# A change to a kernel

A Trainium2 kernel in Tile. Each change is traced through the code before it is run; then its result is given, and at the end why.

## The inputs

From the reference program:

~~~python
kernel_name = 'mk_recurrent_d4_jaxref_r8_efa8a8'
~~~

The reference program's inputs, by name, type and shape:

~~~text
L0_attn_x: float32 [2, 512, 256]
L0_attn_w_qkv: float32 [256, 6144]
L0_attn_w_o: float32 [2048, 256]
L0_ffn_gate_w: float32 [256, 8]
L0_ffn_w1: float32 [8, 256, 1024]
L0_ffn_b1: float32 [8, 1024]
L0_ffn_w2: float32 [8, 1024, 256]
L0_ffn_b2: float32 [8, 256]
L0_ffn_wd: float32 [8, 256, 32]
L0_ffn_wu: float32 [8, 32, 256]
L0_ffn_sw1: float32 [256, 1024]
L0_ffn_sb1: float32 [1024]
L0_ffn_sw2: float32 [1024, 256]
L0_ffn_sb2: float32 [256]
L0_ffn_swd: float32 [256, 32]
L0_ffn_swu: float32 [32, 256]
L1_attn_time_first: float32 [256]
L1_attn_time_mix_k: float32 [1, 1, 256]
L1_attn_time_mix_v: float32 [1, 1, 256]
L1_attn_time_mix_r: float32 [1, 1, 256]
L1_attn_xx: float32 [1, 1, 256]
L1_attn_aa: float32 [1, 1, 256]
L1_attn_bb: float32 [1, 1, 256]
L1_attn_pp: float32 [1, 1, 256]
L1_attn_w_key: float32 [256, 256]
L1_attn_w_value: float32 [256, 256]
L1_attn_w_rec: float32 [256, 256]
L1_attn_w_out: float32 [256, 256]
L1_ffn_weight: float32 [256, 256]
L1_ffn_scale_weight: float32 [256]
L1_ffn_bias: float32 [256]
L2_attn_w_qkv: float32 [256, 768]
L2_attn_w_dense: float32 [256, 256]
L2_ffn_Wg: float32 [8, 256, 256]
L2_ffn_Wu: float32 [8, 256, 256]
L2_ffn_Wd: float32 [8, 256, 256]
L2_ffn_Wr: float32 [256, 8]
L2_ffn_temperature: float32 [1]
L3_attn_wq: float32 [256, 256]
L3_attn_wk: float32 [256, 256]
L3_attn_wv: float32 [256, 256]
L3_attn_wo: float32 [256, 256]
L3_attn_lq1: float32 [32]
L3_attn_lk1: float32 [32]
L3_attn_lq2: float32 [32]
L3_attn_lk2: float32 [32]
L3_ffn_W1: float32 [1024, 256]
L3_ffn_W2: float32 [256, 1024]
L3_ffn_W3: float32 [1024, 256]
~~~

## The kernel

This version passes the check below. Parts that the changes do not touch are left out, as marked.

~~~python
import math
from contextlib import contextmanager
import numpy as np
import concourse.bass as bass
import concourse.tile as tile
from concourse import mybir
from concourse._compat import with_exitstack
F32 = mybir.dt.float32
FR = mybir.dt.float32r
BF = mybir.dt.bfloat16
I32 = mybir.dt.int32
U32 = mybir.dt.uint32
AF = mybir.ActivationFunctionType
ALU = mybir.AluOpType
AX = mybir.AxisListType.X
PSUM = bass.MemoryType.PSUM
DRAM = bass.MemoryType.DRAM
T, D, NT = 1024, 256, 8
E, CAP, SLOT = 8, 160, 320
DUMP = E * SLOT
WG = 1024
NWP = 9
def f32(ap):
    return ap.bitcast(F32)
def cols(a, n=128):
    return slice(a, a + n)
def bc(ap, n):
    return ap.unsqueeze(2).to_broadcast([ap.shape[0], ap.shape[1], n])
class Net:
    def __init__(self, ctx, tc, A, out):
        self.tc, self.nc, self.A, self.out = tc, tc.nc, A, out
        pool = lambda name, bufs, **kw: ctx.enter_context(tc.tile_pool(name=name, bufs=bufs, **kw))
        self.cp = pool("const", 1)
        self.wp = pool("w", NWP)
        self.sp = pool("small", 2)
        self.kp = pool("keep", 4)
        self.dp = pool("scr", 1, space=DRAM)
    def keep(self, tag, dt=F32):
        return self.kp.tile([128, 512], dt, tag=tag, bufs={"gt": 2, "h": 2, "hh": 3, "hl": 3}.get(tag, 4), name=tag)
    @contextmanager
    def psum(self, name, **tags):
        with self.tc.tile_pool(name=name, bufs=1, space=PSUM, reuse_waits="tile") as p:
            self.psp, self.tags = p, tags
            yield
    def pool(self, name, bufs=2):
        return self.tc.tile_pool(name=name, bufs=bufs, reuse_waits="tile")
    def bank(self, tag="mm"):
        k, n = self.tags[tag]
        shape = [128, 512] if k == 1 else [128, k, 512]
        return self.psp.tile(shape, F32, tag=tag, bufs=n, name=tag)
    def setup(self):
        nc, cp, A = self.nc, self.cp, self.A
        xt = cp.tile([128, NT, D], F32, name="x")
        self.x = [xt[:, i] for i in range(NT)]
        src = A["x"].rearrange("(n p) d -> p n d", p=128)
        c = cp.tile([128, CST_N], F32, name="cst")
        self.c = {k: c[:, a:b] for k, (a, b) in CST.items()}
        v = cp.tile([128, VEC_N], F32, name="vec")
        self.v = {k: v[:, a:b] for k, (a, b) in VEC.items()}
        nc.sync.dma_start(out=xt[:, 0:2], in_=src[:, 0:2])
        nc.scalar.dma_start(out=xt[:, 2:4], in_=src[:, 2:4])
        nc.sync.dma_start(out=xt[:, 4:8], in_=src[:, 4:8])
        nc.scalar.dma_start(out=c, in_=A["cst"])
        self.ident = self.c["ident"]
        self.ones = self.c["ones"]
        self.onesr = cp.tile([128, 128], FR, name="onesr")
        nc.vector.tensor_scalar(self.onesr, self.ones, 1.0, None, ALU.mult)
        self.xh = [[cp.tile([128, 512], FR, name=f"xh{h}{c}") for c in range(2)] for h in range(2)]
        self.xl = [[cp.tile([128, 512], FR, name=f"xl{h}{c}") for c in range(2)] for h in range(2)]
        self.late = lambda: nc.sync.dma_start(out=v, in_=A["vec"])
    def split_sb(self, src, hi, lo, eng):
        nc = self.nc
        if eng[0] == "p":
            nc.gpsimd.tensor_scalar(hi, src, 1.0, 0.0, ALU.mult, ALU.add)
        elif eng[0] == "v":
            nc.vector.tensor_scalar(hi, src, 1.0, None, ALU.mult)
        else:
            nc.scalar.activation(hi, src, AF.Identity)
        e = nc.gpsimd if eng[1] == "p" else nc.vector
        e.tensor_tensor(lo, src, f32(hi), ALU.subtract)
    def split_ps(self, ps, hi, lo, scale=None):
        nc = self.nc
        if scale is None:
            nc.scalar.activation(hi, ps, AF.Identity)
            nc.vector.tensor_tensor(lo, ps, f32(hi), ALU.subtract)
        else:
            nc.scalar.activation(hi, ps, AF.Identity, scale=scale)
            nc.vector.scalar_tensor_tensor(lo, ps, scale, f32(hi), ALU.mult, ALU.subtract)
    def raw_w(self, src, n, pool=None):
        raw = (pool or self.wp).tile([128, WG], F32, tag="raw", bufs=3 if pool else 2, name="raw")
        self.nc.sync.dma_start(out=raw[:, :n], in_=src)
        return raw
    def pair_w(self):
        return self.wp.tile([128, WG], FR, tag="wh", name="wh"), self.wp.tile([128, WG], FR, tag="wl", name="wl")
    def split_w(self, raw, n, eng):
        hi, lo = self.pair_w()
        for i, a in enumerate(range(0, n, 512)):
            b = min(n, a + 512) if n - a - 512 > 128 else n
            if b <= a:
                break
            self.split_sb(raw[:, a:b], hi[:, a:b], lo[:, a:b], eng[i % len(eng)])
            if b == n:
                break
        return hi, lo
    def load_w(self, src, n, eng=("av", "ap")):
        return self.split_w(self.raw_w(src, n), n, eng)
    def mm3(self, out, w, x, first=True, last=True):
        mm = self.nc.tensor.matmul
        (wh, wl), (xh, xl) = w, x
        mm(out, wh, xh, start=first, stop=False)
        mm(out, wh, xl, start=False, stop=False)
        mm(out, wl, xh, start=False, stop=last)
    def rsqrt(self, v, scr, n):
        nc = self.nc
        y, t, w = (scr[:, cols(i * n, n)] for i in range(3))
        nc.vector.tensor_scalar(t.bitcast(I32), v.bitcast(I32), 1, None, ALU.arith_shift_right)
        nc.vector.tensor_scalar(w, v, -0.5, None, ALU.mult)
        nc.vector.tensor_scalar(y.bitcast(I32), t.bitcast(I32), -1.0, 1597463007.0, ALU.mult, ALU.add)
        for _ in range(3):
            nc.vector.tensor_tensor(t, y, y, ALU.mult)
            nc.vector.tensor_tensor(t, t, w, ALU.mult)
            nc.vector.scalar_tensor_tensor(y, t, 1.5, y, ALU.add, ALU.mult)
        return y
    def norm(self, halves, xn=None):
        for _ in self.norm_steps(halves, xn):
            pass
    def norm_steps(self, halves, xn=None):
        nc, sp = self.nc, self.sp
        n = 4 * len(halves)
        ids = [4 * h + i for h in halves for i in range(4)]
        st = sp.tile([128, n, 6], F32, tag=f"st{n}", name="st")
        mv = sp.tile([128, n, 2], F32, tag=f"mv{n}", name="mv")
        va = sp.tile([128, 4 * n], F32, tag=f"va{n}", name="va")
        if xn is None:
            t = [self.keep("gt") for _ in range(2)]
            xn = [t[i // 2][:, cols((i % 2) * D, D)] for i in range(4)]
        for k, i in enumerate(ids):
            nc.vector.bn_stats(st[:, k], self.x[i])
            nc.vector.bn_aggr(mv[:, k], st[:, k])
        yield
        nc.vector.tensor_scalar(va[:, 0:n], mv[:, :, 1], 1.0, 1e-5, ALU.mult, ALU.add)
        r = self.rsqrt(va[:, 0:n], va[:, n:], n)
        for k, i in enumerate(ids):
            nc.vector.tensor_scalar(xn[k], self.x[i], mv[:, k, 0:1], r[:, k:k + 1], ALU.subtract, ALU.mult)
        yield
        for a, half in enumerate(halves):
            for cc in range(2):
                p = self.bank()
                for i in range(4):
                    nc.tensor.transpose(p[:, cols(i * 128)], xn[4 * a + i][:, cols(cc * 128)], self.ident)
                self.split_ps(p, self.xh[half][cc], self.xl[half][cc])
                yield
    def xs(self, half, cc, a=0, n=512):
        return self.xh[half][cc][:, cols(a, n)], self.xl[half][cc][:, cols(a, n)]
    def gate(self, g, tag="sT"):
        nc = self.nc
        t = self.keep(tag)
        nc.scalar.activation(t, g, AF.Tanh, scale=0.5)
        nc.vector.scalar_tensor_tensor(t, t, 1.0, g, ALU.add, ALU.mult)
        return t
    def residual(self, half, p):
        nc = self.nc
        for i in range(4):
            t = self.bank()
            for cc in range(2):
                nc.tensor.transpose(t[:, cols(cc * 128)], p[cc][:, cols(i * 128)], self.ident)
            xi = self.x[4 * half + i]
            nc.vector.tensor_tensor(xi, t[:, :D], xi, ALU.add)
            if i % 2:
                yield
    def attn0(self, ap, mid=None):
        nc, A = self.nc, self.A
        sc = 1.0 / math.sqrt(128.0)
        W, acc = {}, {}
        items = [(hg, b, hd) for hg in range(4) for b in range(2) for hd in range(4)]
        st = [dict() for _ in items]
        def w(it, k, cc):
            hg, b, hd = it
            g, h = divmod(hd, 2)
            i, o = divmod(k * 512 + cc * 256 + h * 128, 1024)
            key = (hg, g, i)
            if key not in W:
                W[key] = self.load_w(A["w_a0"][hg * 2 + g, :, cols(i * 1024, 1024)], 1024, ("ap",))
            hi, lo = W[key]
            return hi[:, cols(o)], lo[:, cols(o)]
        def proj(n, k):
            it, d = items[n], st[n]
            p = self.bank()
            for cc in range(2):
                self.mm3(p, w(it, k, cc), self.xs(it[1], cc), cc == 0, cc == 1)
            if k == 2:
                d["v"] = self.keep("big")
                nc.scalar.activation(d["v"], p, AF.Identity)
                return
            th = ap.tile([128, 512], FR, tag=f"h{k}", name=f"h{k}")
            tl = ap.tile([128, 512], FR, tag=f"l{k}", name=f"l{k}")
            self.split_ps(p, th, tl, sc if k == 0 else None)
            d[k] = (th, tl)
        def scores(n, q2):
            d = st[n]
            if q2 == 0:
                d["mx"] = ap.tile([128, 4], F32, tag="mx", bufs=3, name="mx")
                d["ls"] = ap.tile([128, 4], F32, tag="ls", bufs=3, name="ls")
                d["P"] = ap.tile([128, 512], F32, tag="P", name="P")
            P, (qh, ql) = d["P"], d[0]
            s = self.bank("S")
            for i in range(2):
                q = cols((2 * q2 + i) * 128)
                self.mm3(s[:, i], (qh[:, q], ql[:, q]), d[1])
            m, l = (d[k][:, cols(2 * q2, 2)] for k in ("mx", "ls"))
            nc.vector.tensor_reduce(m, s, AX, ALU.max, negate=True)
            es = []
            for i in range(2):
                e = ap.tile([128, 512], F32, tag="e", bufs=4, name="e")
                nc.scalar.activation(e, s[:, i], AF.Exp, bias=m[:, i:i + 1], accum_out=l[:, i:i + 1])
                es.append(e)
            nc.vector.reciprocal(l, l)
            for i in range(2):
                if q2 + i == 0:
                    nc.vector.tensor_scalar(P, es[i], l[:, 0:1], None, ALU.mult)
                else:
                    nc.vector.scalar_tensor_tensor(P, es[i], l[:, i:i + 1], P, ALU.mult, ALU.add)
        def psplit(n):
            d = st[n]
            d["Ps"] = self.keep("hh", FR), self.keep("hl", FR)
            self.split_sb(d["P"], *d["Ps"], "av")
        def colsum(n):
            d = st[n]
            t = self.bank()
            for i in range(2):
                nc.tensor.matmul(t, self.onesr, d["Ps"][i], start=i == 0, stop=i == 1)
            nc.vector.tensor_tensor(d["v"], t, d["v"], ALU.mult)
            d["tv"] = tuple(ap.tile([128, 512], FR, tag=k, name=k) for k in ("tvh", "tvl"))
            self.split_sb(d["v"], *d["tv"], "pp")
        def project_out(n):
            (hg, b, hd), d = items[n], st[n]
            g, h = divmod(hd, 2)
            if hd == 0:
                acc[0] = [self.bank("acc") for _ in range(2)]
            hi, lo = W[(hg, g, 1)]
            for oc in range(2):
                o = 512 + h * 256 + oc * 128
                self.mm3(acc[0][oc], (hi[:, cols(o)], lo[:, cols(o)]), d["tv"], hd == 0, hd == 3)
            if hd == 3:
                for oc in range(2):
                    t = self.sT[b][oc]
                    if hg == 0:
                        nc.scalar.activation(t, acc[0][oc], AF.Identity)
                    else:
                        nc.vector.tensor_tensor(t, acc[0][oc], t, ALU.add)
            st[n].clear()
        N = len(items)
        for k in range(3):
            proj(0, k)
        for n in range(N + 2):
# ... lines 256 to 271 left out
            if n >= 2 and mid is not None:
                next(mid, None)
    def gate_w(self, rp, name):
        raw = rp.tile([128, 256], F32, tag="graw", name="graw")
        self.nc.sync.dma_start(out=raw, in_=self.A[name])
        gh = rp.tile([128, 256], FR, tag="gh", name="gh")
        gl = rp.tile([128, 256], FR, tag="gl", name="gl")
        self.split_sb(raw, gh, gl, "vv")
        return gh, gl
    def logits(self, rp, g, halves):
        nc, n = self.nc, len(halves)
        gh, gl = self.gate_w(rp, g) if isinstance(g, str) else g
        lg = rp.tile([128, 4 * n, 8], F32, tag="lg", name="lg")
        lt = rp.tile([8, 512 * n], F32, tag="lt", name="lt")
        for a, half in enumerate(halves):
            p = self.bank()
            for cc in range(2):
                c = cols(cc * 128)
                self.mm3(p, (gh[:, c], gl[:, c]), self.xs(half, cc), cc == 0, cc == 1)
            nc.scalar.activation(lt[:, cols(a * 512, 512)], p[0:8], AF.Identity)
        tp = self.bank()
# ... lines 293 to 296 left out
    def top1(self, rp, v, oh, m):
        nc = self.nc
        n = v.shape[1]
        cand = rp.tile([128, n, 8], F32, tag="cand", name="cand")
        ci = rp.tile([128, n], F32, tag="ci", name="ci")
        rev = self.c["rev"].rearrange("p (t e) -> p t e", e=8)[:, 0:n]
        nc.vector.tensor_reduce(m, v, AX, ALU.max)
        nc.vector.tensor_tensor(cand, v, bc(m, 8), ALU.is_equal)
        nc.vector.tensor_tensor(cand, cand, rev, ALU.mult)
        nc.vector.tensor_reduce(ci, cand, AX, ALU.max)
        nc.vector.tensor_tensor(oh, rev, bc(ci, 8), ALU.is_equal)
    def route(self, rp, xn):
        nc = self.nc
        t2 = lambda tag: rp.tile([128, 2 * NT], F32, tag=tag, name=tag)
        t4 = lambda tag: rp.tile([128, 2, NT, 8], F32, tag=tag, name=tag)
# ... lines 312 to 316 left out
        m = rp.tile([128, NT], F32, tag="rm", name="rm")
# ... lines 318 to 325 left out
        mk = rp.tile([128, 2, NT], F32, tag="mk", name="mk")
# ... lines 327 to 343 left out
        ps, eb, keep, gi, si = (t2(k) for k in ("psel", "eb", "keep", "gi", "si"))
# ... lines 345 to 350 left out
        self.wk = self.sp.tile([128, 2 * NT], F32, bufs=1, name="wk")
# ... lines 352 to 358 left out
        self.gi = self.sp.tile([128, 2 * NT], U32, bufs=1, name="gidx")
        siu = rp.tile([128, 2 * NT], U32, name="sidx")
# ... lines 361 to 369 left out
    def clear_slots(self, rp):
        nc = self.nc
        self.buf = self.dp.tile([DUMP + 2 * T, D], F32, name="buf")
        self.ybuf = self.dp.tile([DUMP, D], F32, name="ybuf")
        z = rp.tile([128, 512], F32, name="z")
        self.tc.keep_in_program_order(nc.gpsimd.memset(z, 0.0))
        zd = self.buf[0:DUMP].rearrange("(a p r) d -> a p (r d)", p=128, r=2)
        for a in range(10):
            nc.gpsimd.dma_start(out=zd[a], in_=z)
    def hidden(self, c=512):
        return [self.keep(k, dt)[:, :c] for k, dt in (("h", F32), ("hh", FR), ("hl", FR))]
    def ff_weights(self, e, pool, W):
        A = self.A
        src = [(A["w_ff"][e, i], 1024) for i in range(4)]
        src.insert(2, (A["w_fs"][e], 320))
        rp = pool if e < 8 else None
        k = 3 if e < 8 else 2
        raw = [self.raw_w(*src[i], rp) for i in range(k)]
        for i, (_, n) in enumerate(src):
            yield
            if n == 320:
                W[4] = [pool.tile([128, 320], FR, tag=k, bufs=2 if e < 8 else 1, name=k) for k in ("wsh", "wsl")]
                self.split_sb(raw[i][:, :n], *W[4], "vv")
            else:
                W[i - (i > 2)] = self.split_w(raw[i], n, ("av", "ap"))
            if i + k < 5:
                raw.append(self.raw_w(*src[i + k], rp))
    def ff_up(self, e, j, W, X):
        nc = self.nc
        c = SLOT if e < 8 else 512
        p = self.bank()
        r = slice(0, 128 if j < 8 else 32)
        for cc in range(2):
            w, o = (W[cc], cols(j * 128)) if j < 8 else (W[4], cols(cc * 32, 32))
            self.mm3(p[r, :c], (w[0][:, o], w[1][:, o]), X[cc], cc == 0, cc == 1)
        h, hh, hl = self.hidden(c)
        if j < 8:
            b1 = self.v["b1"][:, cols(e * 8 + j, 1)] if e < 8 else self.v["sb1"][:, cols(j, 1)]
            nc.scalar.activation(h[r], p[r, :c], AF.Gelu, bias=b1)
        else:
            nc.scalar.activation(h[r], p[r, :c], AF.Gelu)
        self.split_sb(h[r], hh[r], hl[r], "vv" if e < 8 else "av")
        return hh[r], hl[r], r
    def ff_down(self, e, j, W, H, acc):
        c = SLOT if e < 8 else 512
        hh, hl, r = H
        for oc in range(2):
            w, o = (W[2 + j // 4], (j % 4) * 256 + oc * 128) if j < 8 else (W[4], 64 + oc * 128)
            self.mm3(acc[oc][:, :c], (w[0][r, cols(o)], w[1][r, cols(o)]), (hh, hl), j == 0, j == 8)
    def shared(self, half, W, lag=2):
        nc = self.nc
        X = [self.xs(half, cc) for cc in range(2)]
        H, acc = {}, None
        for n in range(9 + lag):
# ... lines 424 to 429 left out
            yield
        self.shT[half] = [self.keep("big") for _ in range(2)]
        for oc in range(2):
            nc.scalar.activation(self.shT[half][oc], acc[oc], AF.Identity, bias=self.sb2[:, oc:oc + 1], scale=0.2)
        yield
    def experts(self, fp):
        nc = self.nc
        W, X, H, ACC = {}, {}, {}, {}
        items = [(e, j) for e in range(8) for j in range(9)]
        def gather(e):
            rows = fp.tile([128, 3, D], F32, tag="rows", name="rows")
            base = e * SLOT
            nc.sync.dma_start(out=rows[:, 0:2], in_=self.buf[base:base + 256].rearrange("(a p) d -> p a d", p=128))
            nc.sync.dma_start(out=rows[0:64, 2], in_=self.buf[base + 256:base + 320])
            X[e] = []
            for cc in range(2):
                p = self.bank()
                for a in range(3):
                    n = 128 if a < 2 else 64
                    nc.tensor.transpose(p[:, cols(a * 128, n)], rows[:n, a, cols(cc * 128)], self.ident[:n, :n])
                bh = fp.tile([128, SLOT], FR, tag=f"bh{cc}", name="bh")
                bl = fp.tile([128, SLOT], FR, tag=f"bl{cc}", name="bl")
                self.split_ps(p[:, :SLOT], bh, bl)
                X[e].append((bh, bl))
        def finish(e):
            yT = fp.tile([128, 2, SLOT], F32, tag="yT", name="yT")
            for oc in range(2):
                nc.scalar.activation(yT[:, oc], ACC[e][oc][:, :SLOT], AF.Identity, bias=self.v["b2"][:, cols(e * 2 + oc, 1)])
            X[e] = yT
        def back(e):
            yT, base = X[e], e * SLOT
            y = fp.tile([128, 3, D], F32, tag="y", bufs=1, name="y")
            for a in range(3):
                n = 128 if a < 2 else 64
                p = self.bank()
                for oc in range(2):
                    nc.tensor.transpose(p[:n, cols(oc * 128)], yT[:, oc, cols(a * 128, n)], self.ident)
                nc.vector.tensor_copy(y[:n, a], p[:n, :D])
            nc.sync.dma_start(out=self.ybuf[base:base + 256].rearrange("(a p) d -> p a d", p=128), in_=y[:, 0:2])
            nc.sync.dma_start(out=self.ybuf[base + 256:base + 320], in_=y[0:64, 2])
        N, LAG = len(items), 2
        W[0] = {}
        for _ in self.ff_weights(0, fp, W[0]):
            pass
        gather(0)
        yield
        for n in range(N + LAG + 2):
            if n < N:
                e, j = items[n]
                if j == 0 and e < 7:
                    W[e + 1] = {}
                    nxt = self.ff_weights(e + 1, fp, W[e + 1])
                if j in FFW:
                    next(nxt, None)
                if j == 2 and e < 7:
                    gather(e + 1)
                H[n] = self.ff_up(e, j, W[e], X[e])
            if LAG <= n < N + LAG:
                e, j = items[n - LAG]
                if j == 0:
                    ACC[e] = [self.bank("acc") for _ in range(2)]
                self.ff_down(e, j, W[e], H.pop(n - LAG), ACC[e])
                if j == 8:
                    finish(e)
            m = n - LAG - 2
            if 0 <= m and items[m][1] == 8:
                back(items[m][0])
            yield
    def gathers(self, ep, half):
        Y = []
        for i in range(4):
            t = 4 * half + i
            y = [ep.tile([128, D], F32, tag=f"y{k}", bufs=3, name=f"y{k}") for k in range(2)]
            for k in range(2):
                self.nc.gpsimd.indirect_dma_start(
                    out=y[k], out_offset=None, in_=self.ybuf[:, :],
                    in_offset=bass.IndirectOffsetOnAxis(ap=self.gi[:, cols(k * NT + t, 1)], axis=0))
            Y.append(y)
        return Y
# ... lines 509 to 525 left out
    def weights1(self, lp):
        nc, A, v = self.nc, self.A, self.v
        W = []
        om = lp.tile([128, 6], F32, name="om")
        bias = lp.tile([128, 6], F32, name="bias1")
# ... lines 531 to 550 left out
        btf = lp.tile([128, 2], F32, name="btf")
        nc.vector.tensor_tensor(btf, bias[:, 0:2], v["tf"], ALU.add)
        hb = lp.tile([128, 2], F32, name="hb")
        nc.vector.tensor_scalar(hb, bias[:, 4:6], 0.5, None, ALU.mult)
        self.l1 = W, bias, btf, hb
    def half1(self, lp, half):
        nc, sp, v = self.nc, self.sp, self.v
        W, bias, btf, hb = self.l1
        def w(m, cc, oc):
            hi, lo = W[m // 2]
            a = (m % 2) * 512 + cc * 256 + oc * 128
            return hi[:, cols(a)], lo[:, cols(a)]
        def proj(m, oc):
            p = self.bank()
            for cc in range(2):
                self.mm3(p, w(m, cc, oc), self.xs(half, cc), cc == 0, cc == 1)
            return p
        u, gs = [], []
        t5 = lambda tag, dt=F32, bufs=2: lp.tile([128, 512], dt, tag=tag, bufs=bufs, name=tag)
        for oc in range(2):
            b = slice(oc, oc + 1)
            ww, vv, rr, e2 = (t5(k) for k in ("ww", "vv", "rr", "e2"))
            w0 = sp.tile([128, 8], F32, tag="w0", name="w0")
# ... lines 574 to 586 left out
            nc.vector.tensor_tensor(qq, w0[:, 0:1], v["pp"][:, b], ALU.max)
            nc.vector.tensor_tensor(w0[:, 2:3], v["pp"][:, b], qq, ALU.subtract)
# ... lines 589 to 600 left out
            self.split_sb(rr, uh, ul, "av")
# ... lines 602 to 606 left out
        for oc in range(2):
# ... lines 608 to 613 left out
    def ffn2(self, fp, acc):
# ... lines 615 to 617 left out
        G, WB, H = {}, {}, {}
        def load(n, i):
            k, half = pairs[n]
            if half and k >= 2:
                G[(k, 1)] = G[(k, 0)]
            else:
                G.setdefault((k, half), []).append(self.load_w(self.A["w_f2"][3 * k + i], 1024, ("av", "ap")))
        def up(n):
            k, half, odd, f = items[n]
            hi, lo = G[(k, half)][2 * odd]
            pg, pu = self.bank(), self.bank()
            for m, p in ((0, pg), (1, pu)):
                for cc in range(2):
                    a = cols(m * 512 + cc * 256 + f * 128)
                    self.mm3(p, (hi[:, a], lo[:, a]), self.xs(half, cc), cc == 0, cc == 1)
            H[n] = self.hidden()
            h = H[n][0]
            nc.scalar.activation(h, pg, AF.Silu)
            nc.vector.tensor_tensor(h, pu, h, ALU.mult)
        def scale(n):
            k, half, odd, f = items[n]
            e = 2 * k + odd
            if f == 0:
                WB[(e, half)] = fp.tile([128, 4, 128], F32, tag="wb", name="wb")
                nc.sync.dma_start(out=WB[(e, half)], in_=self.wdr[half][:, e:e + 1, :].rearrange("t o c -> o t c").to_broadcast([128, 4, 128]))
            h, hh, hl = H[n]
            nc.gpsimd.tensor_tensor(h, h, WB[(e, half)].rearrange("p t c -> p (t c)"), ALU.mult)
            self.split_sb(h, hh, hl, "av")
            H[n] = (hh, hl)
        def down(n):
            k, half, odd, f = items[n]
            if half not in acc:
                acc[half] = [self.bank("acc") for _ in range(2)]
            hi, lo = G[(k, half)][1]
            hs = H.pop(n)
            for oc in range(2):
                a = cols(odd * 512 + f * 256 + oc * 128)
                self.mm3(acc[half][oc], (hi[:, a], lo[:, a]), hs, n % 16 == 0, n % 16 == 15)
# ... lines 656 to 658 left out
        N, LAG = len(items), 2
# ... lines 660 to 674 left out
    def layers12(self):
        s2, acc = [None, None], {}
        with self.pool("wb", 2) as wbp:
            self.wbp = wbp
            with self.pool("l2", 1) as fp:
                wr = self.gate_w(fp, "wr")
                self.wdr = [self.dp.tile([4, 8, 128], F32, name=f"wdr{h}") for h in range(2)]
                ffn = self.ffn2(wbp, acc)
                with self.pool("e0") as ep, self.pool("l1") as lp:
                    at = self.attn2(fp, lp, s2)
                    self.layer1(ep, lp, fp, wr, ffn, at)
            with self.pool("a3") as ap:
                self.layer3(ap, ffn, acc, s2)
    def layer1(self, ep, lp, fp, wr, ffn, at):
        Wsh, Y = {}, {}
        for _ in self.ff_weights(8, lp, Wsh):
# ... lines 691 to 693 left out
        for n, _ in enumerate(self.shared(0, Wsh)):
            if n >= 3:
                next(w1, None)
        for _ in w1:
            pass
        sh = self.shared(1, Wsh)
        def chain(half):
            yield from self.finish0(ep, half, Y[half])
            if half == 0:
                Y[1] = self.gathers(ep, 1)
            yield from self.norm_steps([half])
            yield from self.half1(lp, half)
            yield from self.norm_steps([half])
            yield from self.router2(fp, wr, half)
        for n, _ in enumerate(chain(0)):
# ... lines 709 to 712 left out
        for _ in sh:
# ... lines 714 to 721 left out
        for _ in y:
            pass
        for _ in at:
            pass
    def close2(self, half, acc, s2):
        for oc in range(2):
            t = self.gate(acc[oc], "gt")
            self.nc.gpsimd.tensor_tensor(s2[oc], t, s2[oc], ALU.mult)
            yield
        yield from self.residual(half, s2)
        yield from self.norm_steps([half])
    def router2(self, rp, wr, half):
        nc = self.nc
        t3 = lambda tag: rp.tile([128, 4, 8], F32, tag=tag, name=tag)
        t2 = lambda tag: rp.tile([128, 4], F32, tag=tag, name=tag)
        lg = self.logits(rp, wr, (half,))
        yield
        rt = rp.tile([128, 1], F32, tag="rt", name="rt")
# ... lines 740 to 752 left out
        nc.scalar.activation(w, d, AF.Exp, scale=-1.0 / 0.1)
        nc.scalar.activation(fb, d, AF.Exp, scale=-1.0 / 0.3)
# ... lines 755 to 764 left out
        def normed(a):
            nc.vector.tensor_reduce(m, a, AX, ALU.add)
            nc.vector.tensor_scalar(m, m, 1e-8, None, ALU.max)
            nc.vector.reciprocal(m, m)
            nc.vector.tensor_tensor(a, a, bc(m, 8), ALU.mult)
# ... lines 770 to 779 left out
        wT = rp.tile([32, 128], F32, tag="wT", name="wT")
# ... lines 781 to 783 left out
    def attn2(self, ap, lp, s2):
        nc, A = self.nc, self.A
        h16 = lambda a: a.rearrange("p (h d) -> p h d", d=16)
        big = lambda dt=F32: self.keep("big", dt)
        qks = lambda half: ap.tile([128, 512], F32, tag="qks", bufs=2, name="qks") if half else big()
        cos, sin = self.c["rope"][:, 0:16], self.c["rope"][:, 16:32].rearrange("p (s j) -> p s j", s=2)
        W = [None, None]
        def weights(half, cc):
# ... lines 792 to 795 left out
            rot, tmp = (lp.tile([128, 512], F32, tag=k, bufs=1, name=k) for k in ("rot", "rtmp"))
# ... lines 797 to 803 left out
            self.split_sb(rot, hi[:, 0:512], lo[:, 0:512], "av")
            self.split_sb(raw[:, 512:1024], hi[:, 512:1024], lo[:, 512:1024], "av")
        for cc in range(2):
            weights(0, cc)
        yield
        vs = ap.tile([128, NT, 256], F32, tag="v2", name="v2")
        pr = ap.tile([128, 2, 2, 4, 16], F32, tag="pr2", name="pr2")
        mx = ap.tile([128, 4, 16], F32, tag="mx2", name="mx2")
        sm = ap.tile([128, 4, 16], F32, tag="sm2", name="sm2")
# ... lines 813 to 827 left out
        def dots(pairs, n):
            for a, b in pairs:
                t = ap.tile([128, 16, 16], F32, tag="qk2", bufs=2, name="qk2")
                nc.gpsimd.tensor_tensor(t, h16(qk[(a, n)][:, 0:256]), h16(qk[(b, n)][:, 256:512]), ALU.mult)
                nc.vector.tensor_reduce(pr[:, a, b, n], t, AX, ALU.add)
        yield from qkv(0)
        for cc in range(2):
            weights(1, cc)
        for n, _ in enumerate(qkv(1)):
# ... lines 837 to 850 left out
        for s in range(2):
            cx, ctxT = [], []
            for n in range(4):
                c = ap.tile([128, 16, 16], F32, tag="cx2", bufs=4, name="cx2")
                t = ap.tile([128, 16, 16], F32, tag="qk2", bufs=2, name="qk2")
# ... lines 856 to 874 left out
    def layer3(self, ap, ffn2, acc, s2):
# ... lines 876 to 878 left out
        for n in range(15, 18):
            next(ffn2)
        def first():
            yield from self.close2(0, acc[0], s2[0])
            yield from at
# ... lines 884 to 890 left out
        for _ in w3:
# ... lines 892 to 895 left out
        for _ in xs:
# ... lines 897 to 904 left out
        for _ in ffn:
            pass
        self.out3(ap, 1)
    def weights3(self, ap):
        nc, A = self.nc, self.A
        self.wat3 = []
        for cc in range(2):
# ... lines 912 to 920 left out
        def fly(a, b):
            nc.vector.tensor_tensor(a, a, b, ALU.add)
            nc.vector.scalar_tensor_tensor(b, b, -2.0, a, ALU.mult, ALU.add)
# ... lines 924 to 934 left out
        had = ap.tile([128, 128], FR, bufs=1, name="hadr")
# ... lines 936 to 950 left out
    def ffn3(self, ap):
# ... lines 952 to 954 left out
        H, ACC = {}, {}
        def up(n):
            half, f = items[n]
            P = []
# ... lines 959 to 973 left out
        def down(n):
            half, f = items[n]
            if f == 0:
                ACC[half] = [self.bank("acc") for _ in range(2)]
            i, o = divmod(f * 256, 1024)
            hs = H.pop(n)
            for oc in range(2):
                a = cols(o + oc * 128)
                self.mm3(ACC[half][oc], (w2[i][0][:, a], w2[i][1][:, a]), hs, f == 0, f == 7)
        N, LAG = len(items), 1
# ... lines 984 to 994 left out
        W, g, Y = self.wat3, self.g3[b], []
        for y in self.y3[b]:
            Y.append((self.keep("hh", FR), self.keep("hl", FR)))
            self.split_sb(y, *Y[-1], "av")
        for oc in range(2):
# ... lines 1000 to 1004 left out
        for n, _ in enumerate(self.residual(b, g)):
            for i in (2 * n, 2 * n + 1):
                nc.sync.dma_start(out=self.out[cols((4 * b + i) * 128)], in_=self.x[4 * b + i])
    def attn3(self, ap):
        nc = self.nc
        W = self.wat3
        lam = ap.tile([128, 4], F32, bufs=1, name="lam")
        lt = ap.tile([128, 32], F32, bufs=1, name="ltmp")
# ... lines 1013 to 1020 left out
        identb = ap.tile([128, 128], BF, bufs=1, name="idb")
        nc.vector.tensor_copy(identb, self.ident)
        mneg = ap.tile([128, 128], BF, bufs=1, name="mneg")
        nc.vector.tensor_scalar(mneg, self.c["tri"], -1.0, 30000.0, ALU.add, ALU.mult)
        ldr = self.dp.tile([2, 128, 64], F32, name="ldr")
        rdr = self.dp.tile([2, 2, 8, 512], F32, name="rdr")
        JS = ((0,), (1, 3), (2,))
        et = lambda tag, dt=F32: ap.tile([128, 512], dt, tag=tag, bufs=2 if tag == "e" else 3, name=tag)
        ctx = {}
        self.y3 = {}
        def qkv(b):
            V = ap.tile([128, 4, 8, VW], FR, tag="V", bufs=2, name="V")
            n = VW - 64
            nc.gpsimd.tensor_scalar(V[:, :, :, 64:VW].rearrange("p n h d -> p (n h) d"), self.ones[:, 0:n].unsqueeze(1).to_broadcast([128, 32, n]), 1.0, 0.0, ALU.mult, ALU.add)
            qn = ap.tile([128, 4, 32, 16], F32, tag="qn", bufs=1, name="qn")
            ms = ap.tile([128, 128], F32, tag="ms", bufs=1, name="ms")
# ... lines 1037 to 1057 left out
        def pack(b, h2):
            qn = ctx[b][1]
            q4 = ap.tile([128, 4, 4, 4, 16], FR, tag="q4", bufs=1, name="q4")
            k4 = ap.tile([128, 4, 4, 4, 16], FR, tag="k4", bufs=1, name="k4")
# ... lines 1062 to 1071 left out
        def turn(b, h):
            out = []
            for src, tag in zip(ctx[(b, h // 2)], ("QT", "KT")):
                dst = ap.tile([128, 512], FR, tag=tag, name=tag)
                p = self.bank()
                for j in range(4):
                    nc.tensor.transpose(p[:, cols(j * 128)], f32(src[:, j, cols(2 * (h % 2), 2)].rearrange("p g s d -> p (g s d)")), self.ident)
                nc.scalar.activation(dst, p, AF.Identity)
                out.append(dst)
            ctx[(b, "T", h)] = out
        def scores(b, h, half, js):
            QT, KT = ctx[(b, "T", h)]
# ... lines 1084 to 1095 left out
        def values(b, h, half, js, es, Y):
            V = ctx[b][0]
# ... lines 1098 to 1113 left out
        def finish(b, Ys):
            L = ap.tile([128, 128], F32, tag="ms", bufs=1, name="L")[:, 0:64]
            nc.sync.dma_start(out=L, in_=ldr[b])
            nc.vector.reciprocal(L, L)
            nc.vector.tensor_scalar(L, L, lam[:, 3:4], None, ALU.mult)
            nc.sync.dma_start(out=rdr[b].rearrange("s h (a c) -> (s h a) c", c=64), in_=L)
            yield
            ys = []
            for hg in range(2):
                R = []
                for half in range(2):
                    R.append(self.keep("big") if b else self.wbp.tile([128, 512], F32, tag="wb", name="R"))
                    nc.sync.dma_start(out=R[half], in_=rdr[b, half, cols(4 * hg, 4)].unsqueeze(1).to_broadcast([4, 32, 512]))
                    if b == 0:
                        yield
                        nc.gpsimd.tensor_tensor(Ys[hg][half], R[half], Ys[hg][half], ALU.mult)
                if b:
                    yield
                    for half in range(2):
                        nc.vector.tensor_tensor(Ys[hg][half], R[half], Ys[hg][half], ALU.mult)
                y = Ys[hg][0]
                nc.vector.tensor_tensor(y, Ys[hg][0], Ys[hg][1], ALU.add)
                ys.append(y)
                yield
            self.y3[b] = ys
# ... lines 1139 to 1144 left out
        for b in range(2):
            Ys = []
            for h in range(8):
                if h % 4 == 0:
                    Ys.append([self.keep("sT" if (b, h) == (1, 0) else "big") for _ in range(2)])
                for half in range(2):
                    for i, js in enumerate(JS):
# ... lines 1152 to 1158 left out
                        if b == 0:
                            k = (h, half, i)
                            if k in Q1:
                                next(q1)
                            elif k == (7, 0, 2):
                                pack(1, 0)
                            elif k == (7, 1, 2):
                                turn(1, 0)
                        elif i == 0:
                            next(fin, None)
                        yield
            while pend:
                values(*pend.pop(0))
            yield
            fin = finish(b, Ys)
        yield from fin
    def layer0(self):
        nc = self.nc
        with self.pool("l0", 1) as pp:
            xn = [pp.tile([128, D], F32, name=f"xn{i}") for i in range(NT)]
            self.sT = [[self.keep("sT") for o in range(2)] for b in range(2)]
            with self.pool("a0") as ap, self.psum("pa0", S=(2, 2), mm=(1, 2), acc=(1, 2)):
                self.norm([0], xn[:4])
                self.norm([1], xn[4:])
                rt = self.route(pp, xn)
                self.attn0(ap, rt)
                for _ in rt:
                    pass
        self.shT = [None, None]
        self.sb2 = self.sp.tile([128, 2], F32, bufs=1, name="sb2s")
        nc.vector.tensor_scalar(self.sb2, self.v["sb2"], 0.2, None, ALU.mult)
        with self.psum("pf", mm=(1, 4), acc=(1, 4)):
            with self.pool("f0") as fp:
                for _ in self.experts(fp):
                    pass
            self.layers12()
FILLX = {0: "s", 1: "s", 2: "s", 3: "s", 4: "s", 5: "", 6: "s", 7: "", 8: "", 12: "s", 16: "s", 17: "s", 18: "s", 19: "", 20: "a",
         21: "s", 22: "", 23: "", 26: "a", 27: "f", 28: "a", 29: "f", 30: "a", 31: "a"}
STEPY = 4
STEPW3 = (1, 1, 0, 0, 0, 0, 0, 0, 0, 0, 1, 1, 1, 1, 1, 1)
STEPX3 = (1,) * 9 + (1, 1, 1, 1, 2, 2, 3)
FFW = (0, 1, 3, 4, 5, 7)
START3, RATE3 = 3, (0.5, 0.25)
LV = 2
Q1 = ((5, 1, 0), (5, 1, 2), (6, 0, 1), (6, 1, 0), (6, 1, 2))
VW = 65
EB = 3
@with_exitstack
def net_kernel(ctx, tc, A, out):
    net = Net(ctx, tc, A, out)
    net.setup()
    net.late()
    net.layer0()
def _spans(parts):
    out, a = {}, 0
    for k, n in parts:
        out[k] = (a, a + n)
        a += n
    return out, a
CST, CST_N = _spans([("ident", 128), ("ones", 128), ("tri", 128), ("had", 128), ("rev", 64), ("ebase", 128), ("kbase", 16), ("drow", 16), ("sel2", 2), ("rope", 32)])
VEC, VEC_N = _spans([("b1", 64), ("b2", 16), ("sb1", 8), ("sb2", 2), ("tf", 2), ("tmk", 2), ("tmv", 2), ("tmr", 2), ("xx", 2), ("aa", 2),
                     ("bb", 2), ("pp", 2), ("fscale", 2), ("fbias", 2), ("temp", 1), ("lq1", 32), ("lk1", 32), ("lq2", 32), ("lk2", 32)])
def _had(n):
    h = np.ones((1, 1), np.float32)
    while h.shape[0] < n:
        h = np.block([[h, h], [h, -h]])
    return h
def _rope():
    inv = (1.0 / np.float32(10000.0) ** (np.arange(0, 16, 2, dtype=np.float32) / np.float32(16))).astype(np.float32)
    cos, sin = np.cos(inv), np.sin(inv)
    return np.concatenate([cos, cos, -sin, sin])[None]
def _constants():
    p = np.arange(128)
    c = np.zeros((128, CST_N), np.float32)
    def put(k, a):
        c[:, CST[k][0]:CST[k][1]] = a
# ... lines 1235 to 1238 left out
    put("rev", np.tile(8 - np.arange(8), NT)[None])
    put("ebase", np.tile(np.arange(8) * SLOT, 2 * NT)[None])
# ... lines 1241 to 1273 left out
    q2 = f["L2_attn_w_qkv"].reshape(D, 16, 3, 16).transpose(0, 2, 1, 3).reshape(D, 768)
# ... lines 1275 to 1283 left out
_OUT_SHAPE = (2, 512, 256)
def kernel(**inputs):
# ... lines 1286 to 1291 left out
    A = {k: nc.dram_tensor(f"in_{k}_dram", a.shape, _mybir.dt.from_np(a.dtype), kind="ExternalInput").ap() for k, a in arrays.items()}
    out = nc.dram_tensor("out_0_dram", (T, D), F32, kind="ExternalOutput").ap()
# ... lines 1294 to 1298 left out
~~~

## The check

Each version is built for the chip and then run in the instruction-level simulator with its race detector on. The run must end, and the outputs must be finite and agree with the reference within bounds. A version can fail by a data race, a semaphore race, a deadlock, NaN or inf, wrong values, a read of memory that it has not written, or a refusal by the build. The simulator fills memory that was never written with NaN and refuses most reads of bytes that still belong to an earlier tile. Tile gives a tile its slot at its first write; tiles of one tag take their slots in the order in which the code first writes them, while other ready work may be reordered; a deadlock over slots is found when the kernel is built.

## Change 1, to the kernel above

~~~diff
--- before.py
+++ after.py
@@ -59,15 +59,16 @@
         self.v = {k: v[:, a:b] for k, (a, b) in VEC.items()}
         nc.sync.dma_start(out=xt[:, 0:2], in_=src[:, 0:2])
         nc.scalar.dma_start(out=xt[:, 2:4], in_=src[:, 2:4])
-        nc.sync.dma_start(out=xt[:, 4:8], in_=src[:, 4:8])
-        nc.scalar.dma_start(out=c, in_=A["cst"])
+        nc.scalar.dma_start(out=c[:, 0:128], in_=A["cst"][:, 0:128])
+        self.first = [self.raw_w(A["w_a0"][0, :, cols(i * 1024, 1024)], 1024) for i in range(2)]
+        nc.scalar.dma_start(out=xt[:, 4:8], in_=src[:, 4:8])
+        nc.scalar.dma_start(out=c[:, 128:], in_=A["cst"][:, 128:])
+        nc.scalar.dma_start(out=v, in_=A["vec"])
         self.ident = self.c["ident"]
         self.ones = self.c["ones"]
         self.onesr = cp.tile([128, 128], FR, name="onesr")
-        nc.vector.tensor_scalar(self.onesr, self.ones, 1.0, None, ALU.mult)
         self.xh = [[cp.tile([128, 512], FR, name=f"xh{h}{c}") for c in range(2)] for h in range(2)]
         self.xl = [[cp.tile([128, 512], FR, name=f"xl{h}{c}") for c in range(2)] for h in range(2)]
-        self.late = lambda: nc.sync.dma_start(out=v, in_=A["vec"])
     def split_sb(self, src, hi, lo, eng):
         nc = self.nc
         if eng[0] == "p":
@@ -180,12 +181,15 @@
             i, o = divmod(k * 512 + cc * 256 + h * 128, 1024)
             key = (hg, g, i)
             if key not in W:
-                W[key] = self.load_w(A["w_a0"][hg * 2 + g, :, cols(i * 1024, 1024)], 1024, ("ap",))
+                if hg + g == 0:
+                    W[key] = self.split_w(self.first[i], 1024, ("av", "ap"))
+                else:
+                    W[key] = self.load_w(A["w_a0"][hg * 2 + g, :, cols(i * 1024, 1024)], 1024, ("ap",))
             hi, lo = W[key]
             return hi[:, cols(o)], lo[:, cols(o)]
         def proj(n, k):
             it, d = items[n], st[n]
-            p = self.bank()
+            p = self.bank("acc")
             for cc in range(2):
                 self.mm3(p, w(it, k, cc), self.xs(it[1], cc), cc == 0, cc == 1)
             if k == 2:
@@ -203,16 +207,15 @@
                 d["ls"] = ap.tile([128, 4], F32, tag="ls", bufs=3, name="ls")
                 d["P"] = ap.tile([128, 512], F32, tag="P", name="P")
             P, (qh, ql) = d["P"], d[0]
-            s = self.bank("S")
+            m, l = (d[k][:, cols(2 * q2, 2)] for k in ("mx", "ls"))
+            es = []
             for i in range(2):
                 q = cols((2 * q2 + i) * 128)
-                self.mm3(s[:, i], (qh[:, q], ql[:, q]), d[1])
-            m, l = (d[k][:, cols(2 * q2, 2)] for k in ("mx", "ls"))
-            nc.vector.tensor_reduce(m, s, AX, ALU.max, negate=True)
-            es = []
-            for i in range(2):
+                s = self.bank()
+                self.mm3(s, (qh[:, q], ql[:, q]), d[1])
+                nc.vector.tensor_reduce(m[:, i:i + 1], s, AX, ALU.max, negate=True)
                 e = ap.tile([128, 512], F32, tag="e", bufs=4, name="e")
-                nc.scalar.activation(e, s[:, i], AF.Exp, bias=m[:, i:i + 1], accum_out=l[:, i:i + 1])
+                nc.scalar.activation(e, s, AF.Exp, bias=m[:, i:i + 1], accum_out=l[:, i:i + 1])
                 es.append(e)
             nc.vector.reciprocal(l, l)
             for i in range(2):
@@ -226,7 +229,9 @@
             self.split_sb(d["P"], *d["Ps"], "av")
         def colsum(n):
             d = st[n]
-            t = self.bank()
+            t = self.bank("acc")
+            if n == 0:
+                nc.vector.tensor_scalar(self.onesr, self.ones, 1.0, None, ALU.mult)
             for i in range(2):
                 nc.tensor.matmul(t, self.onesr, d["Ps"][i], start=i == 0, stop=i == 1)
             nc.vector.tensor_tensor(d["v"], t, d["v"], ALU.mult)
@@ -252,6 +257,7 @@
         N = len(items)
         for k in range(3):
             proj(0, k)
+        yield
         for n in range(N + 2):
             nxt = n + 1 < N
             if nxt:
@@ -269,8 +275,8 @@
                 proj(n + 1, 2)
             if n >= 2:
                 project_out(n - 2)
-            if n >= 2 and mid is not None:
-                next(mid, None)
+            next(mid, None)
+            yield
     def gate_w(self, rp, name):
         raw = rp.tile([128, 256], F32, tag="graw", name="graw")
         self.nc.sync.dma_start(out=raw, in_=self.A[name])
@@ -382,13 +388,13 @@
         A = self.A
         src = [(A["w_ff"][e, i], 1024) for i in range(4)]
         src.insert(2, (A["w_fs"][e], 320))
-        rp = pool if e < 8 else None
-        k = 3 if e < 8 else 2
+        rp = pool if 0 < e < 8 else None
+        k = 3 if 0 < e < 8 else 2
         raw = [self.raw_w(*src[i], rp) for i in range(k)]
         for i, (_, n) in enumerate(src):
             yield
             if n == 320:
-                W[4] = [pool.tile([128, 320], FR, tag=k, bufs=2 if e < 8 else 1, name=k) for k in ("wsh", "wsl")]
+                W[4] = [pool.tile([128, 320], FR, tag=k, bufs=2 if 0 < e < 8 else 1, name=k) for k in ("wsh", "wsl")]
                 self.split_sb(raw[i][:, :n], *W[4], "vv")
             else:
                 W[i - (i > 2)] = self.split_w(raw[i], n, ("av", "ap"))
@@ -432,29 +438,32 @@
         for oc in range(2):
             nc.scalar.activation(self.shT[half][oc], acc[oc], AF.Identity, bias=self.sb2[:, oc:oc + 1], scale=0.2)
         yield
-    def experts(self, fp):
-        nc = self.nc
-        W, X, H, ACC = {}, {}, {}, {}
+    def experts(self):
+        nc = self.nc
+        W, X, H, ACC = {0: {}}, {}, {}, {}
         items = [(e, j) for e in range(8) for j in range(9)]
-        def gather(e):
-            rows = fp.tile([128, 3, D], F32, tag="rows", name="rows")
+        def gather(e, tiles=None):
+            if tiles is None:
+                rows = [fp.tile([128, D], F32, tag=f"rows{a}", name="rows") for a in range(3)]
+                xt = [fp.tile([128, SLOT], FR, tag=f"xe{i}", name="xe") for i in range(4)]
+            else:
+                rows, xt = tiles
             base = e * SLOT
-            nc.sync.dma_start(out=rows[:, 0:2], in_=self.buf[base:base + 256].rearrange("(a p) d -> p a d", p=128))
-            nc.sync.dma_start(out=rows[0:64, 2], in_=self.buf[base + 256:base + 320])
+            for a in range(3):
+                n = 128 if a < 2 else 64
+                nc.sync.dma_start(out=rows[a][:n], in_=self.buf[base + a * 128:base + a * 128 + n])
             X[e] = []
             for cc in range(2):
                 p = self.bank()
                 for a in range(3):
                     n = 128 if a < 2 else 64
-                    nc.tensor.transpose(p[:, cols(a * 128, n)], rows[:n, a, cols(cc * 128)], self.ident[:n, :n])
-                bh = fp.tile([128, SLOT], FR, tag=f"bh{cc}", name="bh")
-                bl = fp.tile([128, SLOT], FR, tag=f"bl{cc}", name="bl")
-                self.split_ps(p[:, :SLOT], bh, bl)
-                X[e].append((bh, bl))
+                    nc.tensor.transpose(p[:, cols(a * 128, n)], rows[a][:n, cols(cc * 128)], self.ident[:n, :n])
+                self.split_ps(p[:, :SLOT], xt[2 * cc], xt[2 * cc + 1])
+                X[e].append((xt[2 * cc], xt[2 * cc + 1]))
         def finish(e):
-            yT = fp.tile([128, 2, SLOT], F32, tag="yT", name="yT")
+            yT = [self.keep("gt")[:, :SLOT] for _ in range(2)]
             for oc in range(2):
-                nc.scalar.activation(yT[:, oc], ACC[e][oc][:, :SLOT], AF.Identity, bias=self.v["b2"][:, cols(e * 2 + oc, 1)])
+                nc.scalar.activation(yT[oc], ACC[e][oc][:, :SLOT], AF.Identity, bias=self.v["b2"][:, cols(e * 2 + oc, 1)])
             X[e] = yT
         def back(e):
             yT, base = X[e], e * SLOT
@@ -463,25 +472,28 @@
                 n = 128 if a < 2 else 64
                 p = self.bank()
                 for oc in range(2):
-                    nc.tensor.transpose(p[:n, cols(oc * 128)], yT[:, oc, cols(a * 128, n)], self.ident)
+                    nc.tensor.transpose(p[:n, cols(oc * 128)], yT[oc][:, cols(a * 128, n)], self.ident)
                 nc.vector.tensor_copy(y[:n, a], p[:n, :D])
             nc.sync.dma_start(out=self.ybuf[base:base + 256].rearrange("(a p) d -> p a d", p=128), in_=y[:, 0:2])
             nc.sync.dma_start(out=self.ybuf[base + 256:base + 320], in_=y[0:64, 2])
         N, LAG = len(items), 2
-        W[0] = {}
-        for _ in self.ff_weights(0, fp, W[0]):
-            pass
-        gather(0)
+        pp, tags = self.pp, [f"xn{i}" for i in range(NT)]
+        t = lambda i, dt=F32: pp.tile([128, SLOT], dt, tag=f"xn{i}", name="xe0")
+        yield from self.ff_weights(0, pp, W[0])
+        yield
+        gather(0, ([t(i)[:, :D] for i in range(3)], [t(i, FR) for i in range(3, 7)]))
         yield
         for n in range(N + LAG + 2):
             if n < N:
                 e, j = items[n]
-                if j == 0 and e < 7:
+                if n == 2:
+                    fp = self.fp
+                if j == (0 if e else 2) and e < 7:
                     W[e + 1] = {}
                     nxt = self.ff_weights(e + 1, fp, W[e + 1])
-                if j in FFW:
+                if j in (FFW if e else FFW0):
                     next(nxt, None)
-                if j == 2 and e < 7:
+                if j == (2 if e else 4) and e < 7:
                     gather(e + 1)
                 H[n] = self.ff_up(e, j, W[e], X[e])
             if LAG <= n < N + LAG:
@@ -1174,30 +1186,44 @@
         yield from fin
     def layer0(self):
         nc = self.nc
-        with self.pool("l0", 1) as pp:
-            xn = [pp.tile([128, D], F32, name=f"xn{i}") for i in range(NT)]
-            self.sT = [[self.keep("sT") for o in range(2)] for b in range(2)]
-            with self.pool("a0") as ap, self.psum("pa0", S=(2, 2), mm=(1, 2), acc=(1, 2)):
-                self.norm([0], xn[:4])
-                self.norm([1], xn[4:])
-                rt = self.route(pp, xn)
-                self.attn0(ap, rt)
-                for _ in rt:
-                    pass
         self.shT = [None, None]
         self.sb2 = self.sp.tile([128, 2], F32, bufs=1, name="sb2s")
-        nc.vector.tensor_scalar(self.sb2, self.v["sb2"], 0.2, None, ALU.mult)
-        with self.psum("pf", mm=(1, 4), acc=(1, 4)):
-            with self.pool("f0") as fp:
-                for _ in self.experts(fp):
-                    pass
+        with self.psum("ps", mm=(1, 4), acc=(1, 4)):
+            with self.pool("l0", 1) as pp:
+                self.pp = pp
+                xn = [pp.tile([128, SLOT], F32, tag=f"xn{i}", name=f"xn{i}")[:, :D] for i in range(NT)]
+                self.sT = [[self.keep("sT") for o in range(2)] for b in range(2)]
+                with self.pool("a0") as ap:
+                    self.norm([0], xn[:4])
+                    ex = self.experts()
+                    def mid():
+                        yield from self.norm_steps([1], xn[4:])
+                        yield from self.route(pp, xn)
+                        for _ in range(GAP0):
+                            yield
+                        for _ in range(7):
+                            next(ex)
+                            yield
+                    mids = mid()
+                    for _ in self.attn0(ap, mids):
+                        pass
+                    for _ in mids:
+                        pass
+                    for _ in range(2):
+                        next(ex)
+                nc.vector.tensor_scalar(self.sb2, self.v["sb2"], 0.2, None, ALU.mult)
+                with self.pool("f0") as self.fp:
+                    for _ in ex:
+                        pass
             self.layers12()
 FILLX = {0: "s", 1: "s", 2: "s", 3: "s", 4: "s", 5: "", 6: "s", 7: "", 8: "", 12: "s", 16: "s", 17: "s", 18: "s", 19: "", 20: "a",
          21: "s", 22: "", 23: "", 26: "a", 27: "f", 28: "a", 29: "f", 30: "a", 31: "a"}
 STEPY = 4
+GAP0 = 5
 STEPW3 = (1, 1, 0, 0, 0, 0, 0, 0, 0, 0, 1, 1, 1, 1, 1, 1)
 STEPX3 = (1,) * 9 + (1, 1, 1, 1, 2, 2, 3)
 FFW = (0, 1, 3, 4, 5, 7)
+FFW0 = (2, 3, 4, 5, 6, 7)
 START3, RATE3 = 3, (0.5, 0.25)
 LV = 2
 Q1 = ((5, 1, 0), (5, 1, 2), (6, 0, 1), (6, 1, 0), (6, 1, 2))
@@ -1207,7 +1233,6 @@
 def net_kernel(ctx, tc, A, out):
     net = Net(ctx, tc, A, out)
     net.setup()
-    net.late()
     net.layer0()
 def _spans(parts):
     out, a = {}, 0
~~~

### Trace

1. Hunks in order.
- setup: `cst` load cut at column 128, x[4:8] and `vec` moved to the scalar queue, two `raw` tiles loaded early as `self.first`, `onesr` write removed, `late` removed.
- attn0 `w`: keys with hg+g==0 split from `self.first`.
- attn0 `proj`: bank tag `mm` becomes `acc`.
- attn0 `scores`: one `mm` bank per i instead of a two-bank `S` tile.
- attn0 `colsum`: `acc` bank, and `onesr` written at n==0.
- attn0 loop: becomes a generator; `next(mid, None)` runs for every n; a yield follows.
- ff_weights: expert 0 takes raw from `wp` with k=2, `wsh`/`wsl` with one buffer.
- experts: per-a `rows` tiles, `xe` tiles, `yT` from tag `gt`, expert 0 on tags `xn{i}`, `fp` read late from `self.fp`, FFW0.
- layer0: one PSUM pool `ps` with mm 4 and acc 4; `norm([1])` moved into `mid`; experts started inside `mid`.
- net_kernel: `net.late()` dropped.

2. setup. `c[:, 0:128]` and `c[:, 128:]` together cover the tile; `ident` is columns 0 to 128, the first transposes' operand. x is covered by 0:2, 2:4 and 4:8. `v` is loaded in place of `late`. `self.wp` exists since `__init__`, so `raw_w` is callable. Both `raw` slots are taken by `self.first`, and the `split_w` calls for keys (0,0,0) and (0,0,1) read them. Item 0 needs offsets k*512+cc*256: k=0 and 1 in i=0, k=2 in i=1, so both are split during `proj(0, k)`, before any other raw load. Closed.

3. `onesr`: is it written before it is read? `colsum(0)` writes it just before the matmul that reads it, and later colsums come after. `self.ones` is columns 128 to 256, loaded by the second `cst` transfer. Closed.

4. PSUM: mm 4 plus acc 4 is 8 banks of 2 KiB, the whole per-partition space as the Trainium skill's PSUM page gives it. `scores` writes [128,512] fp32, exactly one bank. The `accum_out` column and bias column are `l[:, i:i+1]` and `m[:, i:i+1]`, both written before use. In `acc`, project_out holds two slots from hd 0 to hd 3, leaving two for `proj` and `colsum`, whose tiles are drained by `split_ps` or one vector op. Slots come from the free pool, so nothing printed closes a cycle.

5. attn0 with `mid`. The question is whether `xh[1]`/`xl[1]` are written before an item of b=1 reads them. Before, `self.norm([1], xn[4:])` ran ahead of attn0. Now only `self.norm([0], xn[:4])` does, and `mid` starts with `yield from self.norm_steps([1], xn[4:])`.

6. Trips of `norm_steps([1])`. n=4. Advance 1: bn_stats and bn_aggr. Advance 2: `va`, rsqrt, `xn[k]` for k 0..3. Advance 3: half 1, cc=0, `split_ps(p, self.xh[1][0], self.xl[1][0])`. Advance 4: cc=1, writing `xh[1][1]` and `xl[1][1]`. Four advances are needed.

7. Who advances it? layer0 runs `for _ in self.attn0(ap, mids): pass`, so the yields of attn0, the new one after `proj(0, k)` included, advance nothing. In attn0, the printed advance is `next(mid, None)` at the end of each trip, after `proj(n + 1, 2)`. Trip n=0 makes advance 1, n=1 advance 2, n=2 advance 3, n=3 advance 4.

8. Which trip first needs half 1? `items` runs hg, then b, then hd: items 0 to 3 are (0,0,0..3), item 4 is (0,1,0). `proj(4, k)` is issued in trip n=3, since the loop projects n+1. `proj` calls `self.xs(it[1], cc)` with it[1]=1 for cc 0 and 1. At that point three advances have been made: `xh[1][0]` is written, `xh[1][1]` and `xl[1][1]` are not. The printed line `proj(n + 1, 2)` stands before `next(mid, None)` in the same trip, so at least k=2 reads them early.

9. Could something else close it? Part of the attn0 loop body is left out; those lines are unchanged by the diff, and the printed `next(mid, ...)` is the advance visible. The tiles come from `cp` and have no other writer before: `norm([0])` writes `self.xh[0]` and `self.xl[0]`, not half 1. Tile orders by the trace: the later write becomes a write after the read, so no scheduling can put advance 4 ahead of `proj(4, 2)`. The matmul therefore takes bytes of a tile that has had no write. This does not close.

10. Remaining places. experts: `ff_weights(0)` yields five times, then a yield follows, then gather(0) and a yield: seven advances, as `range(7)` asks. Two more from `for _ in range(2)` run trips n=0 and n=1, and `fp = self.fp` is read at n==2, inside `with self.pool("f0") as self.fp`. Trips 0 and 1 touch no `fp`: j in FFW0 starts at 2, and gather(1) is at j==4. FFW0 has six entries, enough to exhaust the five-part generator. Closed.

11. Reuse of `xn{i}`: shape [128, 320] fits both uses at 1280 bytes; the first `xe0` write waits for the release of `xn`, whose readers come earlier in `mid`. `yT` takes both `gt` slots, freed after `back`'s transposes. `b2` and `sb2` come from `v`, loaded in setup. The route lines are left out and not guessed at.

12. Weighing: slots, banks and the expert hand-over close on printed lines. The one fault is steps 6 to 9, fixed by trace order and so met on every schedule: item 4's projection reads `xh[1][1]` and `xl[1][1]` one advance before `norm_steps([1])` writes them. The forecast is a failure by a read of memory that was never written, in trip n=3 of attn0.

Verdict before the run: it reads memory that it has not written, or goes out of bounds (chance of passing: 7 in 100).

### Result

The version read memory that it had not written, or went out of bounds.

~~~text
RuntimeError: Attempt to read data for sbuf tensor xh11_86 (id: 15) accessed memory that's uninitialized
~~~

## Trying a fix

Steps 6 to 8 found this fault: `xh11_86` is `self.xh[1][1]`, which `proj(4, 2)` reads in trip 3 before the fourth advance of `mid`. The repair must supply one earlier advance. Placing it after item 0's projections keeps half 1 inside `mid`.

~~~diff
--- before.py
+++ after.py
@@ -258,4 +258,5 @@
         for k in range(3):
             proj(0, k)
+        next(mid, None)
         yield
         for n in range(N + 2):
~~~

Four advances now precede trip 3: one before the loop and one in each of trips 0 to 2. The fourth writes `xh[1][1]` and `xl[1][1]`, so every projection of item 4 follows them. `route`, `GAP0` and the seven expert advances move one trip earlier; expert 0 then takes its `wh` and `wl` slots earlier too. Each tag has 9 and expert 0 takes 4, which makes a slot deadlock unlikely, though left-out lines may hide another fault. Chance of passing: 83 in 100.

The patched version deadlocked.

~~~text
DeadlockException: Deadlock detected!
Tile raw_2652 (needed by I-2653, InstDMACopy from kernel.py::92) is waiting for a slot of tag 'raw' (without tag= or offset=, a tile's tag is its name) of pool 'w' (bufs=2); all of that tag's slots are held by raw_2647, raw_2649.
If the tiles on a line above must be live at the same time, raise bufs= for their tag or give some of them another tag.
  line 1320, in kernel: with _tile.TileContext(nc) as tc:
~~~

### A second try, on top of the first

The first fault is gone; the patch fell short by moving expert 0's start one trip earlier. `raw_2647` and `raw_2649` are likely the two tiles that `ff_weights(0)` loads from `w` before its first yield. `raw_2652`, waiting on line 92, is then the load of an `attn0` projection. Their slots free only after expert 0's `split_w`, whose `wh` tile is first written after attention's. That attention `wh` needs `raw_2652`, so a cycle closes. Attention makes 16 keys (4 hg, 2 g, 2 i), the last in `proj(26, 2)`, trip 25. The first `next(ex)` must follow it, which the count `GAP0` does not guarantee. Counting keys in `w` supplies that order whatever number of yields the left-out `route` has, and keeps the overlap.

~~~diff
--- before.py
+++ after.py
@@ -186,4 +186,5 @@
                 else:
                     W[key] = self.load_w(A["w_a0"][hg * 2 + g, :, cols(i * 1024, 1024)], 1024, ("ap",))
+                self.nw = len(W)
             hi, lo = W[key]
             return hi[:, cols(o)], lo[:, cols(o)]
@@ -1202,4 +1203,6 @@
                         yield from self.route(pp, xn)
                         for _ in range(GAP0):
+                            yield
+                        while self.nw < 16:
                             yield
                         for _ in range(7):
~~~

Expert 0 now starts no earlier than the end of trip 25, when all 16 attention weights have been loaded and split in code order. No attention `raw` tile can then follow expert 0's first two. Its 4 pairs and the 4 of the last head group make 8 of 9 slots. The wait ends before `mids` is drained. The remaining risk is a fault in the later hand-over that the build had not reached. Chance of passing: 86 in 100.

The patched version passed the check.

The run confirms that both faults are gone: half 1 is written before item 4 is projected, and the build finds no slot deadlock. The patch cures them. It gives up a start of expert 0 before the end of trip 25, while expert 0's loads may still overlap the later trips. `GAP0` alone and each hunk alone are not proven; how often the left-out `route` yields is not printed, and that `raw_2652` is an attention load is inferred from the code and the numbering. The patched version was not run on a chip.

## Why change 1 failed

A tile read that is traced before its first write finds bytes that the tile has not written, here uninitialised memory; this comes from the code and the message. The passing kernel was protected by `self.norm([1], xn[4:])` standing before attn0.

The second fault has its own rule: tiles of one tag are first written in code order. Expert 0 keeps two `raw` tiles of pool `w` across a yield, so an attention load between them and their `split_w` waits on slots whose release stands behind that load's own `wh`. The failing version had already passed the build, where slot deadlocks are found, so it did not meet this one. The earlier advance of the first try likely took away its margin of one trip.

A chip would be harmed by the early read too (not run): in the traced order, the matmul takes whatever bytes SBUF holds there.

The trace in hindsight. The forecast was right. Steps 6 to 8 decided it, and the message names the tile that they leave unwritten. A recount finds one slip that does not bear on the verdict: step 4 has the `acc` tiles of `proj` and `colsum` drained by `split_ps` or one vector op, but `proj` with k == 2 is drained by the scalar `nc.scalar.activation(d["v"], p, AF.Identity)`.

Step 9 rested partly on left-out loop lines, and said so; the message confirms that nothing there advances `mid` early enough. Step 11 closed the `xn{i}` reuse with `route` left out.

Step 10 counted the advances of the expert hand-over but did not ask which attention loads stand between expert 0's first two `raw` loads and their splits. The first try showed that this matters: one advance earlier, the build deadlocked. Step 12 therefore said too much when it had the slots and the expert hand-over close on printed lines, since the trip in which expert 0 starts depends on the yields of the left-out `route`. The patched version ties the start to the 16 keys, keeps the rest of the hand-over and passes.

To carry over. When a producer that ran to its end before a loop becomes a generator stepped once per trip, count the steps up to its last write and compare with the trip of the first read, noting whether the step comes before or after that read within the trip. Before moving any step, check what later steps of the same generator hold across a yield, and tie their start to the event that they need where a count of steps does not guarantee it.
